# A change to a kernel

A Trainium2 kernel in raw Bass. Each change is traced through the code before it is run; then its result is given, and at the end why.

## The inputs

From the reference program:

~~~python
kernel_name = 'mk_rec_standalone_d1_rec_r8_16dac0'
~~~

The reference program's inputs, by name, type and shape:

~~~text
r_keys: float32 [512, 1024, 64]
r_queries: float32 [512, 64]
L0_rec_W_att: float32 [64, 64]
L0_rec_gru_Wx: float32 [64, 192]
L0_rec_gru_Wh: float32 [64, 192]
L0_rec_gru_b_in: float32 [192]
L0_rec_gru_b_rec: float32 [192]
L0_rec_agru_Wx: float32 [64, 128]
L0_rec_agru_Wh: float32 [64, 128]
L0_rec_agru_b: float32 [128]
~~~

## The kernel

This version passes the check below. Parts that the changes do not touch are left out, as marked.

~~~python
from contextlib import ExitStack
import concourse.bass as bass
from concourse import mybir
F32 = mybir.dt.float32
BF16 = mybir.dt.bfloat16
ALU = mybir.AluOpType
ACT = mybir.ActivationFunctionType
AX_X = mybir.AxisListType.X
P = 128
CHUNK = 4
BODY = 2 * CHUNK
def recurrent_attention_kernel(nc, keys_t, queries_t, weight_columns, bias_columns, agru_b_row, out):
    n_chunks, _, chunk_cols = keys_t.shape
    U = weight_columns.shape[0]
    COLS = chunk_cols // CHUNK
    T = n_chunks * CHUNK
    GC = COLS // 2
    GROUPS = (0, 1)
    HALVES = P // U
    TM = T // P
    BM = HALVES * COLS // P
    assert HALVES == 2 and GC == P and T % BODY == 0
    BODIES = T // BODY
    ROW0 = BODY
    PAIRS, ONES = 32 // BODY, 16 // BODY
    outs_dram = nc.dram_tensor("gru_outputs", (BODIES, 2, P, CHUNK, COLS), F32).ap()
    logits_dram = nc.dram_tensor("logits", (T + ROW0, HALVES, COLS), F32).ap()
    attn_dram = nc.dram_tensor("attention", (HALVES, T, COLS), F32).ap()
# ... lines 29 to 31 left out
    with ExitStack() as ctx:
        def sb(name, shape, dtype=F32):
            return ctx.enter_context(nc.sbuf_tensor(name, shape, dtype))
        def bank(name):
            return ctx.enter_context(nc.psum_tensor(name, [P, 512], F32))
        def sem(name):
            return ctx.enter_context(nc.semaphore(name))
        def sems(name):
            return [sem(f"{name}_{'ab'[g]}") for g in GROUPS]
        PARTS = ((0, slice(0, GC // 2)), (1, slice(GC // 2, GC)))
        def part_sems(name):
            return [[sem(f"{name}_{'ab'[g]}{part}") for part, _ in PARTS] for g in GROUPS]
        weights = sb("weights", [P, 11, U])
        GX_Z, GX_R, GX_H, GH_Z, GH_R, GH_H, AX_R, AX_C, AH_R, AH_C, ATT = range(11)
        BIASES = 6
        B_R, B_Z, B_RH, B_XH, B_AR, B_AC = range(BIASES)
# ... lines 48 to 71 left out
        a_new = sb("a_new", [P, 2, COLS])
        a_kept = sb("a_kept", [P, 2, COLS])
        state = sb("state", [P, 2, COLS])
        r_bank = [bank(f"r_bank_{'ab'[g]}") for g in GROUPS]
        z_bank = [bank(f"z_bank_{'ab'[g]}") for g in GROUPS]
# ... lines 77 to 83 left out
        x_loaded = [sem("x_loaded_0"), sem("x_loaded_1")]
        x_used = sem("x_used")
        h_ready, r_summed, rh_summed, z_summed = sems("h_ready"), sems("r_summed"), sems("rh_summed"), sems("z_summed")
        xr_summed, xz_summed, xh_summed = sems("xr_summed"), sems("xz_summed"), sems("xh_summed")
        r_ready, z_ready, zr_ready = sems("r_ready"), sems("z_ready"), sems("z_rest_ready")
        gated_ready, cand_ready, new_ready = part_sems("gated_ready"), part_sems("cand_ready"), part_sems("new_ready")
        kept_ready, prod_ready = sems("kept_ready"), sems("prod_ready")
        outs_stored = [sem("outs_stored_0"), sem("outs_stored_1")]
        logits_summed, logits_copied, logits_stored = sem("logits_summed"), sem("logits_copied"), sem("logits_stored")
        rows_loaded = [sem("rows_loaded_early"), sem("rows_loaded_last")]
        turned, turned_copied, max_ready = sem("turned"), sem("turned_copied"), sem("max_ready")
# ... lines 95 to 98 left out
        axr_summed, axc_summed, ar_summed, rc_summed = (
            sems(name) for name in ("axr_summed", "axc_summed", "ar_summed", "rc_summed"))
        ar_ready, rest_ready = sems("ar_ready"), sem("rest_ready")
        agated_ready, acand_ready, anew_ready = sems("agated_ready"), sems("acand_ready"), sems("anew_ready")
        s_ready, akept_ready = sems("s_ready"), sems("akept_ready")
        out_stored, table_loaded = sem("out_stored"), sem("table_loaded")
        def gcols(g):
            return slice(g * GC, (g + 1) * GC)
        def hid_part(g):
            return c_bank[g][:, 0:GC]
        def inp_part(g):
            return c_bank[g][:, GC:2 * GC]
        def lanes(half):
            return slice(half * U, (half + 1) * U)
        def h_at(s):
            s = s % BODY
            return h[:, s // CHUNK, s % CHUNK, :]
        def x_at(s):
            s = s % BODY
            return x[:, s // CHUNK, s % CHUNK, :]
        def attn_at(s):
            return attn[:, s // CHUNK, s % CHUNK, :]
        N_WEIGHT_DMAS = HALVES + 1
        N_TURN = TM * BM
        PER_COPY = 4
        N_COPY = N_TURN // PER_COPY
        assert TM == 2 * PER_COPY and BM == 4
        def turn_bank(n):
            return (r_bank + z_bank)[n % 4]
        block = ctx.enter_context(nc.Block())
        @block.sync
        def _(sp):
            def load_x(dram, k, b):
                for half in range(HALVES):
                    rows = lanes(half)
                    src = (dram[k, b, rows] if isinstance(k, int)
                           else dram[bass.ds(k, 1), b, rows].rearrange("a p s c -> (a p) s c"))
                    sp.dma_start(x[lanes(1 - half), b], src).then_inc(x_loaded[b], 16)
            def store_outs(k, b):
                for g in GROUPS:
                    sp.wait_ge(h_ready[g], k * BODY + (CHUNK * (b + 1) + 1))
                dst = (outs_dram[k, b] if isinstance(k, int)
                       else outs_dram[bass.ds(k, 1), b].rearrange("a p s c -> (a p) s c"))
                sp.dma_start(dst, h[:, b]).then_inc(outs_stored[b], 16)
            def store_logits(k):
                sp.wait_ge(logits_copied, k * BODY + BODY)
                for half in range(HALVES):
                    dst = (logit_bodies[k, half] if isinstance(k, int)
                           else logit_bodies[bass.ds(k, 1), half].rearrange("a i c -> (a i) c"))
                    sp.dma_start(dst, logit_rows[half * U:half * U + BODY, :]).then_inc(logits_stored, 16)
            def load_attn(k, b):
                for half in range(HALVES):
                    src = (attn_bodies[k, b, half].rearrange("(a s) c -> a s c", a=1) if isinstance(k, int)
                           else attn_bodies[bass.ds(k, 1), b, half])
                    sp.dma_start(attn[lanes(half), b],
                                 src.broadcast_to((U, CHUNK, COLS))).then_inc(a_loaded[b], 16)
# ... lines 155 to 177 left out
            sp.sem_inc(x_loaded[0], 32)
            def load_rows(m0, m1, part):
                for half in range(HALVES):
                    sp.dma_start(time_rows[:, m0:m1, half * COLS:(half + 1) * COLS],
                                 logits_dram[ROW0 + m0 * P:ROW0 + m1 * P, half].rearrange("(m p) c -> p m c", p=P)
                                 ).then_inc(rows_loaded[part], 16)
            EARLY = (ROW0 + (TM - 1) * P) // BODY
            sp.wait_ge(logits_stored, 32 * (EARLY + 1))
# ... lines 186 to 189 left out
            store_logits(BODIES)
            sp.wait_ge(logits_stored, 32 * (BODIES + 2))
            load_rows(TM - 1, TM, 1)
            for b in range(2):
                sp.wait_ge(outs_stored[b], 16 * (BODIES + 1))
            sp.wait_ge(x_used, T)
            sp.wait_ge(xh_summed[0], T + 1)
            for b in range(2):
                load_x(outs_dram, 0, b)
            for half in range(HALVES):
                sp.wait_ge(back_copied, (half + 1) * BM // HALVES)
                sp.wait_ge(back_copied_late, (half + 1) * BM // HALVES)
                for m0, m1, part in ((0, 1, 0), (1, TM, 1)):
                    sp.dma_start(attn_dram[half, m0 * P:m1 * P].rearrange("(m p) c -> p m c", p=P),
                                 time_rows[:, m0:m1, half * COLS:(half + 1) * COLS]).then_inc(attn_stored[part], 16)
            sp.wait_ge(attn_stored[0], 16 * HALVES)
            for b in range(2):
                load_attn(0, b)
            sp.wait_ge(attn_stored[1], 16 * HALVES)
            with sp.Fori(0, BODIES - 1) as k:
                for b in range(2):
                    sp.wait_ge(x_used, k * BODY + (T + CHUNK * (b + 1)))
                    load_x(outs_dram, k + 1, b)
                    for g in GROUPS:
                        sp.wait_ge(anew_ready[g], k * BODY + (CHUNK * (b + 1) + 1))
                    sp.wait_ge(rest_ready, k * BODY + (CHUNK * (b + 1) + 1))
                    load_attn(k + 1, b)
            for loaded, count in ((x_loaded[0], 2 * BODIES + 1), (a_loaded[0], BODIES)):
                sp.wait_ge(loaded, 32 * count)
                sp.sem_inc(loaded, 32)
            for g in GROUPS:
                sp.wait_ge(s_ready[g], T + 1)
            sp.dma_start(out, state[:, (T - 1) % 2, :]).then_inc(out_stored, 16)
            sp.wait_ge(out_stored, 16)
        @block.gpsimd
        def _(pool):
            nc.gpsimd.memset(ident[:], 0.0).then_inc(id_zeroed, 1)
            pool.wait_ge(id_zeroed, 1)
            nc.gpsimd.affine_select(out=ident[:], in_=ident[:], compare_op=ALU.not_equal, fill=1.0, base=0,
                                    pattern=[[-1, P]], channel_multiplier=1).then_inc(id_ready, 1)
            for g in GROUPS:
                pool.sem_inc(kept_ready[g], 1)
                pool.sem_inc(prod_ready[g], 1)
                nc.gpsimd.memset(a_kept[:, 1, gcols(g)], 0.0).then_inc(akept_ready[g], 1)
            pool.wait_ge(qw_ready, 1)
            def product(s, g):
                nc.gpsimd.tensor_tensor(prod[:, (s - 1) % BODY, gcols(g)], h_at(s - 1)[:, gcols(g)], qw[:, gcols(g)],
                                        ALU.mult).then_inc(prod_ready[g], 1)
            with pool.Fori(0, T, BODY) as t0:
                for s in range(BODY):
                    due = t0 + (s + 2)
                    if s % 4 == 0:
                        summed = t0 + (s + 5)
                    for g in GROUPS:
                        pool.wait_ge(z_ready[g], due)
                        nc.gpsimd.tensor_tensor(kept[:, g], z_gate[:, g], h_at(s - 1)[:, gcols(g)],
                                                ALU.mult).then_inc(kept_ready[g], 1)
                        if g == 0 and s % 4 == 0:
                            pool.wait_ge(logits_summed, summed)
                        product(s, g)
            for g in GROUPS:
                pool.wait_ge(h_ready[g], T + 1)
                product(BODY, g)
            with pool.Fori(0, T, BODY) as t0:
                for s in range(BODY):
                    done, due = t0 + (s + 1), t0 + (s + 2)
                    for g in GROUPS:
                        pool.wait_ge(s_ready[g], done)
                        if g == 0:
                            pool.wait_ge(rest_ready, due)
                        nc.gpsimd.tensor_tensor(a_kept[:, s % 2, gcols(g)], attn_rest[:, s % 2, gcols(g)],
                                                state[:, (s - 1) % 2, gcols(g)], ALU.mult).then_inc(akept_ready[g], 1)
        @block.scalar
        def _(act):
            for g in GROUPS:
                for q in (r_ready[g], z_ready[g], zr_ready[g], ar_ready[g]):
                    act.sem_inc(q, 1)
            act.sem_inc(rest_ready, 1)
            act.wait_ge(consts_ready, 3)
            nc.scalar.activation(r_gate[:, 0, 0:1], prod[:, BODY - 2, 0:1], ACT.Sigmoid).then_inc(table_loaded, 1)
            act.wait_ge(table_loaded, 1)
            def copy_logits(t0):
                act.wait_ge(logits_summed, t0 + (BODY + 2))
                act.wait_ge(logits_stored, t0 * PAIRS + 32)
                nc.scalar.activation(logit_rows[:], logit_bank[:, 0:COLS], ACT.Copy).then_inc(logits_copied, BODY)
            with act.Fori(0, T, BODY) as t0:
                for s in range(BODY):
                    if s == 2:
                        copy_logits(t0)
                    due = t0 + (s + 2)
                    for g in GROUPS:
                        act.wait_ge(r_summed[g], due)
                        nc.scalar.activation(r_gate[:, g], r_bank[g][:, 0:GC], ACT.Sigmoid).then_inc(r_ready[g], 1)
                        act.wait_ge(z_summed[g], due)
                        nc.scalar.activation(z_gate[:, g], z_bank[g][:, 0:GC], ACT.Sigmoid).then_inc(z_ready[g], 1)
                        nc.scalar.activation(z_rest[:, g], z_bank[g][:, 0:GC], ACT.Sigmoid,
                                             scale=-1.0).then_inc(zr_ready[g], 1)
            copy_logits(T)
            for m in range(BM):
                act.wait_ge(stat_ready, m + 1)
                nc.scalar.activation(batch_rows[:, m], batch_rows[:, m], ACT.Exp, bias=softmax_stat[:, 1, m:m + 1],
                                     accum_out=softmax_stat[:, 2, m:m + 1]).then_inc(exp_ready, 1)
            nc.scalar.activation(r_gate[:, 0, 0:1], prod[:, BODY - 2, 0:1], ACT.Sigmoid).then_inc(table_loaded, 1)
            act.wait_ge(table_loaded, 2)
            for m in range(BM):
                act.wait_ge(back, 2 * m + 2)
                nc.scalar.activation(time_rows[:, PER_COPY:, m * P:(m + 1) * P],
                                     turn_bank(2 * m + 1)[:].rearrange("p (k c) -> p k c", k=PER_COPY),
                                     ACT.Copy).then_inc(back_copied_late, 1)
            def rest(s):
                nc.scalar.activation(attn_rest[:, s % 2], attn_at(s % BODY), ACT.Copy, bias=1.0,
                                     scale=-1.0).then_inc(rest_ready, 1)
            act.wait_ge(a_loaded[0], 32)
            rest(0)
            with act.Fori(0, T, BODY) as t0:
                for s in range(BODY):
                    done, due = t0 + (s + 1), t0 + (s + 2)
                    for g in GROUPS:
                        act.wait_ge(ar_summed[g], due)
                        nc.scalar.activation(r_gate[:, g], r_bank[g][:, 0:GC], ACT.Sigmoid).then_inc(ar_ready[g], 1)
                        if g == 0:
                            act.wait_ge(akept_ready[1], done)
                            if (s + 1) % CHUNK == 0:
                                act.wait_ge(a_loaded[(s + 1) // CHUNK % 2], t0 * PAIRS + 32 * (1 + (s + 1) // BODY))
                            rest(s + 1)
        @block.vector
        def _(dve):
# ... lines 317 to 325 left out
            nc.vector.tensor_copy(bias_sum[:, B_RH], bias_raw[:, 5])
            nc.vector.tensor_copy(bias_sum[:, B_XH], bias_raw[:, 2]).then_inc(split_done, 1)
            dve.wait_ge(split_done, 2)
            nc.vector.tensor_copy(bias_part[:, 0], bias_sum[:]).then_inc(split_done, 1)
# ... lines 330 to 337 left out
            dve.wait_ge(qw_summed, 1)
            nc.vector.tensor_copy(qw[:], logit_bank[:, 0:COLS]).then_inc(qw_ready, 1)
            for g in GROUPS:
                for q in (*gated_ready[g], *cand_ready[g], *new_ready[g], agated_ready[g], acand_ready[g]):
                    dve.sem_inc(q, 1)
                nc.vector.memset(h_at(-1)[:, gcols(g)], 0.0).then_inc(h_ready[g], 1)
                nc.vector.memset(a_new[:, 1, gcols(g)], 0.0).then_inc(anew_ready[g], 1)
            nc.vector.memset(state[:, 1, gcols(0)], 0.0).then_inc(s_ready[0], 1)
            def vec_parts(g):
                return vec_bank[:, g * GC:(g + 1) * GC], vec_bank[:, (2 + g) * GC:(3 + g) * GC]
            def gru_gated(due, s, g):
                dve.wait_ge(rh_summed[g], due)
                dve.wait_ge(r_ready[g], due)
                for part, c in PARTS:
                    nc.vector.tensor_tensor(gated[:, g, c], hid_part(g)[:, c], r_gate[:, g, c],
                                            ALU.mult).then_inc(gated_ready[g][part], 1)
            def gru_cand(due, s, g):
                cand, _ = vec_parts(g)
                for part, c in PARTS:
                    dve.wait_ge(gated_ready[g][part], due)
                    nc.vector.tensor_tensor(cand[:, c], inp_part(g)[:, c], gated[:, g, c],
                                            ALU.add).then_inc(cand_ready[g][part], 1)
            def gru_new(due, s, g):
                cand, new = vec_parts(g)
                for part, c in PARTS:
                    dve.wait_ge(cand_ready[g][part], due)
                    if part == 0:
                        dve.wait_ge(zr_ready[g], due)
                    nc.vector.scalar_tensor_tensor(new[:, c], cand[:, c], 0.0, z_rest[:, g, c],
                                                   ALU.max, ALU.mult).then_inc(new_ready[g][part], 1)
            def gru_h(due, stored, s, g):
                _, new = vec_parts(g)
                for part, c in PARTS:
                    dve.wait_ge(new_ready[g][part], due)
                    if part == 0:
                        dve.wait_ge(kept_ready[g], due)
                        if g == 0 and s % CHUNK == 0:
                            dve.wait_ge(outs_stored[s // CHUNK], stored)
                    last = nc.vector.tensor_tensor(h_at(s)[:, gcols(g)][:, c], new[:, c], kept[:, g, c], ALU.add)
                last.then_inc(h_ready[g], 1)
            with dve.Fori(0, T, BODY) as t0:
                stored = t0 * ONES + 16
# ... lines 380 to 386 left out
            for n in range(N_COPY):
# ... lines 388 to 391 left out
                if part == 1:
# ... lines 393 to 395 left out
                    nc.vector.tensor_scalar(softmax_stat[:, 1, m:m + 1], softmax_stat[:, 0, m:m + 1], -1.0, None,
                                            ALU.mult).then_inc(stat_ready, 1)
            for m in range(BM):
                dve.wait_ge(exp_ready, m + 1)
                nc.vector.reciprocal(softmax_stat[:, 3, m:m + 1], softmax_stat[:, 2, m:m + 1]).then_inc(stat_ready, 1)
                dve.wait_ge(stat_ready, BM + m + 1)
                nc.vector.tensor_scalar(batch_rows[:, m], batch_rows[:, m], softmax_stat[:, 3, m:m + 1], None,
                                        ALU.mult).then_inc(probs_ready, 1)
            for m in range(BM):
                dve.wait_ge(back, 2 * m + 1)
                nc.vector.tensor_copy(time_rows[:, 0:PER_COPY, m * P:(m + 1) * P],
                                      turn_bank(2 * m)[:].rearrange("p (k c) -> p k c", k=PER_COPY)
                                      ).then_inc(back_copied, 1)
            def agru_gated(due, s, g):
                dve.wait_ge(ar_ready[g], due)
                dve.wait_ge(rc_summed[g], due)
                nc.vector.tensor_tensor(gated[:, g], hid_part(g), r_gate[:, g], ALU.mult).then_inc(agated_ready[g], 1)
            def agru_cand(due, s, g):
                cand, _ = vec_parts(g)
                dve.wait_ge(agated_ready[g], due)
                dve.wait_ge(axc_summed[g], due)
                nc.vector.tensor_tensor(cand, z_bank[g][:, 0:GC], gated[:, g], ALU.add).then_inc(acand_ready[g], 1)
            def agru_new(due, pairs, s, g):
                cand, _ = vec_parts(g)
                dve.wait_ge(acand_ready[g], due)
                if g == 0 and s % CHUNK == 0:
                    dve.wait_ge(a_loaded[s // CHUNK], pairs)
                nc.vector.scalar_tensor_tensor(a_new[:, s % 2, gcols(g)], cand, 0.0, attn_at(s)[:, gcols(g)],
                                               ALU.max, ALU.mult).then_inc(anew_ready[g], 1)
            def agru_sum(done, s, g):
                dve.wait_ge(akept_ready[g], done)
                dve.wait_ge(anew_ready[g], done)
                nc.vector.tensor_tensor(state[:, s % 2, gcols(g)], a_new[:, s % 2, gcols(g)],
                                        a_kept[:, s % 2, gcols(g)], ALU.add).then_inc(s_ready[g], 1)
            with dve.Fori(0, T, BODY) as t0:
                pairs = t0 * PAIRS + 32
# ... lines 432 to 443 left out
            agru_sum(T + 1, T - 1, 1)
        @block.tensor
        def _(pe):
            def own(dst, w, moving, start, stop):
                for half in range(HALVES):
                    last = nc.tensor.matmul(dst[lanes(half)], weights[lanes(half), w], moving[lanes(half)],
                                            start=start, stop=stop, skip_group_check=True)
                return last
            def from_x(dst, w, moving, start):
                for half in range(HALVES):
                    last = nc.tensor.matmul(dst[lanes(half)], weights[lanes(1 - half), w], moving[lanes(1 - half)],
                                            start=start, stop=False, skip_group_check=True)
                return last
            def add_bias(dst, part, stop=False):
                for half in range(HALVES):
                    last = nc.tensor.matmul(dst[lanes(half)], bias_w[lanes(1 - half), part], ones[lanes(1 - half)],
                                            start=False, stop=stop, skip_group_check=True)
                return last
            def alone():
                pe.wait_ge(consts_ready, 3)
            counts = [pe.alloc_register(f"pe_count_{i}") for i in range(4)]
            def count(i, base, more):
                pe.reg_add(counts[i], base, more)
                return counts[i]
            pe.wait_ge(w_loaded, 16 * N_WEIGHT_DMAS)
            own(logit_bank[:, 0:COLS], ATT, q_t[:], True, True).then_inc(qw_summed, 1)
            for g in GROUPS:
                for q in (r_summed[g], rh_summed[g], z_summed[g], ar_summed[g], rc_summed[g], axc_summed[g]):
# ... lines 472 to 475 left out
            pe.wait_ge(bias_loaded, 16 * 3 * HALVES)
            def gru_x_r(g, s):
                from_x(r_bank[g][:, 0:GC], GX_R, x_at(s)[:, gcols(g)], True)
                add_bias(r_bank[g][:, 0:GC], B_R).then_inc(xr_summed[g], 1)
            def gru_x_z(g, s):
                from_x(z_bank[g][:, 0:GC], GX_Z, x_at(s)[:, gcols(g)], True)
                add_bias(z_bank[g][:, 0:GC], B_Z).then_inc(xz_summed[g], 1)
            def gru_x_h(g, s):
                last = from_x(inp_part(g), GX_H, x_at(s)[:, gcols(g)], True)
                add_bias(inp_part(g), B_XH)
                add_bias(hid_part(g), B_RH).then_inc(xh_summed[g], 1)
                return last
            def logit(i, g, last):
                for half in range(HALVES):
                    mm = nc.tensor.matmul(logit_bank[lanes(half), gcols(g)],
                                          row_sum[lanes(half), BODY - 1 - i:BODY - 1 - i + U],
                                          prod[lanes(half), i, gcols(g)],
                                          start=(i == 0 and g == 0), stop=last, skip_group_check=True)
                return mm
            pe.wait_ge(x_loaded[0], 32)
            gru_x_r(0, 0)
            gru_x_z(0, 0)
            gru_x_h(0, 0)
            with pe.Fori(0, T, BODY) as t0:
                soon, full = count(0, t0, 1), count(2, t0, BODY)
                for s in range(BODY):
                    due, soon = soon, count((s + 1) % 2, t0, s + 2)
                    for g in GROUPS:
                        hs = h_at(s - 1)[:, gcols(g)]
                        o, n, due_o = 1 - g, s + g, (due, soon)[g]
                        next_chunk = g == 1 and n % CHUNK == 0
                        if next_chunk:
                            loads = count(3, t0 * PAIRS, (n // BODY + 1) * 32)
                        i = (s - 2) % BODY
                        alone()
                        if next_chunk:
                            pe.wait_ge(x_loaded[n // CHUNK % 2], loads)
                        if s == 2 and g == 0:
                            pe.wait_ge(logits_copied, full)
                        pe.wait_ge(prod_ready[g], due)
                        pe.wait_ge(xr_summed[g], due)
                        pe.wait_ge(xz_summed[g], due)
                        pe.wait_ge(r_ready[o], due_o)
                        pe.wait_ge(h_ready[g], due)
                        own(r_bank[g][:, 0:GC], GH_R, hs, False, True).then_inc(r_summed[g], 1)
                        gru_x_r(o, n)
                        own(z_bank[g][:, 0:GC], GH_Z, hs, False, True).then_inc(z_summed[g], 1)
                        alone()
                        pe.wait_ge(zr_ready[o], due_o)
                        pe.wait_ge(xh_summed[g], due)
                        own(hid_part(g), GH_H, hs, False, True).then_inc(rh_summed[g], 1)
                        gru_x_z(o, n)
                        mm = logit(i, g, i == BODY - 1)
                        if g == 1:
                            mm.then_inc(logits_summed, 1)
                        alone()
                        pe.wait_ge(cand_ready[o][1], due_o)
                        last = gru_x_h(o, n)
                        if g == 0 and s % CHUNK == CHUNK - 1:
                            last.then_inc(x_used, CHUNK)
            for i in (BODY - 2, BODY - 1):
                for g in GROUPS:
                    pe.wait_ge(prod_ready[g], T + i - (BODY - 3))
                    mm = logit(i, g, i == BODY - 1)
                mm.then_inc(logits_summed, 1)
            pe.wait_ge(id_ready, 1)
            pe.wait_ge(xh_summed[0], T + 1)
            for g in GROUPS:
                pe.wait_ge(zr_ready[g], T + 1)
            for n in range(N_COPY):
                part, m = n // BM, n % BM
                if m == 0:
                    pe.wait_ge(rows_loaded[part], 16 * HALVES)
                if n >= 4:
                    pe.wait_ge(turned_copied, n - 3)
                for k in range(PER_COPY):
                    last = nc.tensor.transpose(turn_bank(n)[:, k * P:(k + 1) * P],
                                               time_rows[:, part * PER_COPY + k, m * P:(m + 1) * P], ident[:])
                last.then_inc(turned, 1)
            for n in range(N_COPY):
                m, part = n // 2, n % 2
                pe.wait_ge(probs_ready, m + 1)
                if n >= 4:
                    pe.wait_ge((back_copied, back_copied_late)[part], m - 1)
                for k in range(PER_COPY):
                    last = nc.tensor.transpose(turn_bank(n)[:, k * P:(k + 1) * P],
# ... lines 562 to 566 left out
            def agru_x_r(g, s):
                from_x(r_bank[g][:, 0:GC], AX_R, x_at(s)[:, gcols(g)], True)
                add_bias(r_bank[g][:, 0:GC], B_AR).then_inc(axr_summed[g], 1)
            def agru_x_c(g, s):
                last = from_x(z_bank[g][:, 0:GC], AX_C, x_at(s)[:, gcols(g)], True)
                add_bias(z_bank[g][:, 0:GC], B_AC, stop=True).then_inc(axc_summed[g], 1)
                return last
            def from_kept(g, s):
                return a_kept[:, (s - 1) % 2, gcols(g)]
            pe.wait_ge(x_loaded[0], 32 * (BODIES + 2))
            agru_x_r(0, 0)
            agru_x_c(0, 0)
            pe.wait_ge(akept_ready[0], 1)
            own(c_bank[0][:, 0:GC], AH_C, from_kept(0, 0), True, False)
            pe.wait_ge(axr_summed[0], 1)
            own(r_bank[0][:, 0:GC], AH_R, from_kept(0, 0), False, False)
            with pe.Fori(0, T, BODY) as t0:
                soon = count(0, t0, 1)
                for s in range(BODY):
                    due, soon = soon, count((s + 1) % 2, t0, s + 2)
                    for g in GROUPS:
                        ns = a_new[:, (s - 1) % 2, gcols(g)]
                        o, n, due_o = 1 - g, s + g, (due, soon)[g]
                        next_chunk = g == 1 and n % CHUNK == 0
                        if next_chunk:
                            loads = count(3, t0 * PAIRS, 32 * (BODIES + 1 + 2 * (n // BODY)))
                        alone()
                        if next_chunk:
                            pe.wait_ge(x_loaded[n // CHUNK % 2], loads)
                        pe.wait_ge(ar_ready[o], due_o)
                        pe.wait_ge(anew_ready[g], due)
                        own(r_bank[g][:, 0:GC], AH_R, ns, False, True).then_inc(ar_summed[g], 1)
                        agru_x_r(o, n)
                        own(hid_part(g), AH_C, ns, False, True).then_inc(rc_summed[g], 1)
                        alone()
                        pe.wait_ge(axr_summed[o], due_o)
                        pe.wait_ge(agated_ready[o], due_o)
                        pe.wait_ge(akept_ready[o], due_o)
                        own(hid_part(o), AH_C, from_kept(o, n), True, False)
                        own(r_bank[o][:, 0:GC], AH_R, from_kept(o, n), False, False)
                        alone()
                        pe.wait_ge(acand_ready[o], due_o)
                        last = agru_x_c(o, n)
                        if g == 0 and s % CHUNK == CHUNK - 1:
                            last.then_inc(x_used, CHUNK)
def kernel(r_keys, r_queries, L0_rec_W_att, L0_rec_gru_Wx, L0_rec_gru_Wh, L0_rec_gru_b_in, L0_rec_gru_b_rec,
           L0_rec_agru_Wx, L0_rec_agru_Wh, L0_rec_agru_b):
# ... lines 614 to 616 left out
    B, T, E = r_keys.shape
    half = B // 2
    keys = np.asarray(r_keys).reshape(2, half, T // CHUNK, CHUNK, E)
    arrays = {
# ... lines 621 to 626 left out
        "agru_b_row": np.tile(np.asarray(L0_rec_agru_b).reshape(1, 2, 1, E), (1, 1, 2, 1)).reshape(1, 2, 2 * E),
# ... lines 628 to 630 left out
    args = [nc.dram_tensor(f"in_{k}", v.shape, F32, kind="ExternalInput").ap() for k, v in arrays.items()]
    out = nc.dram_tensor("out_state", (2 * E, half), F32, kind="ExternalOutput").ap()
# ... lines 633 to 637 left out
~~~

## The check

Each version is built for the chip and then run in the instruction-level simulator with its race detector on. The run must end, and the outputs must be finite and agree with the reference within bounds. A version can fail by a data race, a semaphore race, a deadlock, NaN or inf, wrong values, a read of memory that it has not written, or a refusal by the build. The simulator fills memory that was never written with NaN and refuses most reads of bytes that still belong to an earlier tile. The race detector takes semaphore waits and drains, with what follows from them, as order. Queue order serves between TensorE's matmuls and transposes, except in the row-tile case below; on another engine it does not order a compute instruction's write after an earlier compute instruction's read, whatever the distance. It also counts as data races, when nothing orders them, two engines on one PSUM bank and 32-partition quadrant, reads included; two matmuls from different row tiles of one tiling mode into one bank and quadrant; and two Pool instructions in which different Q7 cores both read or both write the same 16 partitions, the cores being counted from each operand's start partition. A wait on an engine's compute instruction covers its earlier compute instructions. Most reads of SBUF or PSUM bytes last written under another tensor's name are refused, padding included.

## Change 1, to the kernel above

~~~diff
--- before.py
+++ after.py
@@ -88,6 +88,7 @@
         r_ready, z_ready, zr_ready = sems("r_ready"), sems("z_ready"), sems("z_rest_ready")
         gated_ready, cand_ready, new_ready = part_sems("gated_ready"), part_sems("cand_ready"), part_sems("new_ready")
         kept_ready, prod_ready = sems("kept_ready"), sems("prod_ready")
+        h_last, x_last = sems("h_last"), sem("x_last")
         outs_stored = [sem("outs_stored_0"), sem("outs_stored_1")]
         logits_summed, logits_copied, logits_stored = sem("logits_summed"), sem("logits_copied"), sem("logits_stored")
         rows_loaded = [sem("rows_loaded_early"), sem("rows_loaded_last")]
@@ -99,9 +100,14 @@
         axr_summed, axc_summed, ar_summed, rc_summed = (
             sems(name) for name in ("axr_summed", "axc_summed", "ar_summed", "rc_summed"))
         ar_ready, rest_ready = sems("ar_ready"), sem("rest_ready")
-        agated_ready, acand_ready, anew_ready = sems("agated_ready"), sems("acand_ready"), sems("anew_ready")
+        agated_ready, acand_ready = sems("agated_ready"), sems("acand_ready")
+        anew_ready = [[sem(f"anew_ready_{'ab'[g]}{parity}") for parity in range(2)] for g in GROUPS]
         s_ready, akept_ready = sems("s_ready"), sems("akept_ready")
         out_stored, table_loaded = sem("out_stored"), sem("table_loaded")
+        FIRST = BODY + 1
+        def seen_by_pe(s, g):
+            return s + 2 if g == 0 else (s + 1 if s else FIRST)
+        ANEW = [s // 2 + 1 + s % 2 for s in range(BODY)]
         def gcols(g):
             return slice(g * GC, (g + 1) * GC)
         def hid_part(g):
@@ -136,7 +142,10 @@
                     sp.dma_start(x[lanes(1 - half), b], src).then_inc(x_loaded[b], 16)
             def store_outs(k, b):
                 for g in GROUPS:
-                    sp.wait_ge(h_ready[g], k * BODY + (CHUNK * (b + 1) + 1))
+                    if isinstance(k, int) and b == 1:
+                        sp.wait_ge(h_last[g], 1)
+                    else:
+                        sp.wait_ge(z_summed[g], k * BODY + (CHUNK * (b + 1) + 2))
                 dst = (outs_dram[k, b] if isinstance(k, int)
                        else outs_dram[bass.ds(k, 1), b].rearrange("a p s c -> (a p) s c"))
                 sp.dma_start(dst, h[:, b]).then_inc(outs_stored[b], 16)
@@ -193,7 +202,7 @@
             for b in range(2):
                 sp.wait_ge(outs_stored[b], 16 * (BODIES + 1))
             sp.wait_ge(x_used, T)
-            sp.wait_ge(xh_summed[0], T + 1)
+            sp.wait_ge(x_last, 1)
             for b in range(2):
                 load_x(outs_dram, 0, b)
             for half in range(HALVES):
@@ -211,7 +220,7 @@
                     sp.wait_ge(x_used, k * BODY + (T + CHUNK * (b + 1)))
                     load_x(outs_dram, k + 1, b)
                     for g in GROUPS:
-                        sp.wait_ge(anew_ready[g], k * BODY + (CHUNK * (b + 1) + 1))
+                        sp.wait_ge(s_ready[g], k * BODY + (CHUNK * (b + 1) + 1))
                     sp.wait_ge(rest_ready, k * BODY + (CHUNK * (b + 1) + 1))
                     load_attn(k + 1, b)
             for loaded, count in ((x_loaded[0], 2 * BODIES + 1), (a_loaded[0], BODIES)):
@@ -248,7 +257,7 @@
                             pool.wait_ge(logits_summed, summed)
                         product(s, g)
             for g in GROUPS:
-                pool.wait_ge(h_ready[g], T + 1)
+                pool.wait_ge(h_last[g], 1)
                 product(BODY, g)
             with pool.Fori(0, T, BODY) as t0:
                 for s in range(BODY):
@@ -262,8 +271,9 @@
         @block.scalar
         def _(act):
             for g in GROUPS:
-                for q in (r_ready[g], z_ready[g], zr_ready[g], ar_ready[g]):
-                    act.sem_inc(q, 1)
+                act.sem_inc(z_ready[g], 1)
+                for q in (r_ready[g], zr_ready[g], ar_ready[g]):
+                    act.sem_inc(q, FIRST)
             act.sem_inc(rest_ready, 1)
             act.wait_ge(consts_ready, 3)
             nc.scalar.activation(r_gate[:, 0, 0:1], prod[:, BODY - 2, 0:1], ACT.Sigmoid).then_inc(table_loaded, 1)
@@ -338,16 +348,24 @@
             dve.wait_ge(qw_summed, 1)
             nc.vector.tensor_copy(qw[:], logit_bank[:, 0:COLS]).then_inc(qw_ready, 1)
             for g in GROUPS:
-                for q in (*gated_ready[g], *cand_ready[g], *new_ready[g], agated_ready[g], acand_ready[g]):
+                for q in (*gated_ready[g], cand_ready[g][0], *new_ready[g], agated_ready[g]):
                     dve.sem_inc(q, 1)
+                for q in (cand_ready[g][1], acand_ready[g]):
+                    dve.sem_inc(q, FIRST)
                 nc.vector.memset(h_at(-1)[:, gcols(g)], 0.0).then_inc(h_ready[g], 1)
-                nc.vector.memset(a_new[:, 1, gcols(g)], 0.0).then_inc(anew_ready[g], 1)
+                nc.vector.memset(a_new[:, 1, gcols(g)], 0.0).then_inc(anew_ready[g][1], 1)
+                dve.sem_inc(anew_ready[g][1], BODY // 2)
+                if g == 1:
+                    dve.sem_inc(anew_ready[g][0], BODY // 2)
             nc.vector.memset(state[:, 1, gcols(0)], 0.0).then_inc(s_ready[0], 1)
             def vec_parts(g):
                 return vec_bank[:, g * GC:(g + 1) * GC], vec_bank[:, (2 + g) * GC:(3 + g) * GC]
             def gru_gated(due, s, g):
                 dve.wait_ge(rh_summed[g], due)
-                dve.wait_ge(r_ready[g], due)
+                if s == 0:
+                    dve.wait_ge(r_summed[g], due)
+                    dve.wait_ge(z_summed[g], due)
+                dve.wait_ge(r_ready[g], s + 2)
                 for part, c in PARTS:
                     nc.vector.tensor_tensor(gated[:, g, c], hid_part(g)[:, c], r_gate[:, g, c],
                                             ALU.mult).then_inc(gated_ready[g][part], 1)
@@ -360,9 +378,9 @@
             def gru_new(due, s, g):
                 cand, new = vec_parts(g)
                 for part, c in PARTS:
-                    dve.wait_ge(cand_ready[g][part], due)
+                    dve.wait_ge(cand_ready[g][part], (due, s + 2)[part])
                     if part == 0:
-                        dve.wait_ge(zr_ready[g], due)
+                        dve.wait_ge(zr_ready[g], s + 2)
                     nc.vector.scalar_tensor_tensor(new[:, c], cand[:, c], 0.0, z_rest[:, g, c],
                                                    ALU.max, ALU.mult).then_inc(new_ready[g][part], 1)
             def gru_h(due, stored, s, g):
@@ -407,7 +425,7 @@
                                       turn_bank(2 * m)[:].rearrange("p (k c) -> p k c", k=PER_COPY)
                                       ).then_inc(back_copied, 1)
             def agru_gated(due, s, g):
-                dve.wait_ge(ar_ready[g], due)
+                dve.wait_ge(ar_ready[g], s + 2)
                 dve.wait_ge(rc_summed[g], due)
                 nc.vector.tensor_tensor(gated[:, g], hid_part(g), r_gate[:, g], ALU.mult).then_inc(agated_ready[g], 1)
             def agru_cand(due, s, g):
@@ -417,14 +435,14 @@
                 nc.vector.tensor_tensor(cand, z_bank[g][:, 0:GC], gated[:, g], ALU.add).then_inc(acand_ready[g], 1)
             def agru_new(due, pairs, s, g):
                 cand, _ = vec_parts(g)
-                dve.wait_ge(acand_ready[g], due)
+                dve.wait_ge(acand_ready[g], s + 2)
                 if g == 0 and s % CHUNK == 0:
                     dve.wait_ge(a_loaded[s // CHUNK], pairs)
                 nc.vector.scalar_tensor_tensor(a_new[:, s % 2, gcols(g)], cand, 0.0, attn_at(s)[:, gcols(g)],
-                                               ALU.max, ALU.mult).then_inc(anew_ready[g], 1)
+                                               ALU.max, ALU.mult).then_inc(anew_ready[g][s % 2], 1)
             def agru_sum(done, s, g):
                 dve.wait_ge(akept_ready[g], done)
-                dve.wait_ge(anew_ready[g], done)
+                dve.wait_ge(anew_ready[g][s % 2], ANEW[s % BODY])
                 nc.vector.tensor_tensor(state[:, s % 2, gcols(g)], a_new[:, s % 2, gcols(g)],
                                         a_kept[:, s % 2, gcols(g)], ALU.add).then_inc(s_ready[g], 1)
             with dve.Fori(0, T, BODY) as t0:
@@ -444,13 +462,17 @@
             agru_sum(T + 1, T - 1, 1)
         @block.tensor
         def _(pe):
-            def own(dst, w, moving, start, stop):
+            def own(dst, w, moving, start, stop, taken=None):
                 for half in range(HALVES):
                     last = nc.tensor.matmul(dst[lanes(half)], weights[lanes(half), w], moving[lanes(half)],
                                             start=start, stop=stop, skip_group_check=True)
+                    if half == 0 and taken:
+                        last.then_inc(*taken)
                 return last
-            def from_x(dst, w, moving, start):
-                for half in range(HALVES):
+            def from_x(dst, w, moving, start, then=None):
+                for half in range(HALVES):
+                    if half == 1 and then:
+                        pe.wait_ge(*then)
                     last = nc.tensor.matmul(dst[lanes(half)], weights[lanes(1 - half), w], moving[lanes(1 - half)],
                                             start=start, stop=False, skip_group_check=True)
                 return last
@@ -480,68 +502,77 @@
             def gru_x_z(g, s):
                 from_x(z_bank[g][:, 0:GC], GX_Z, x_at(s)[:, gcols(g)], True)
                 add_bias(z_bank[g][:, 0:GC], B_Z).then_inc(xz_summed[g], 1)
-            def gru_x_h(g, s):
-                last = from_x(inp_part(g), GX_H, x_at(s)[:, gcols(g)], True)
-                add_bias(inp_part(g), B_XH)
+            def gru_x_h(g, s, then=None, taken=None):
+                last = from_x(inp_part(g), GX_H, x_at(s)[:, gcols(g)], True, then)
+                mm = add_bias(inp_part(g), B_XH)
+                if taken:
+                    mm.then_inc(*taken)
                 add_bias(hid_part(g), B_RH).then_inc(xh_summed[g], 1)
                 return last
-            def logit(i, g, last):
+            def logit(i, g, last, taken=None):
                 for half in range(HALVES):
                     mm = nc.tensor.matmul(logit_bank[lanes(half), gcols(g)],
                                           row_sum[lanes(half), BODY - 1 - i:BODY - 1 - i + U],
                                           prod[lanes(half), i, gcols(g)],
                                           start=(i == 0 and g == 0), stop=last, skip_group_check=True)
+                    if half == 0 and taken:
+                        mm.then_inc(*taken)
                 return mm
             pe.wait_ge(x_loaded[0], 32)
             gru_x_r(0, 0)
             gru_x_z(0, 0)
             gru_x_h(0, 0)
+            pe.wait_ge(xr_summed[0], 1)
+            for g in GROUPS:
+                for q in (r_ready[g], zr_ready[g], cand_ready[g][1], ar_ready[g], acand_ready[g]):
+                    pe.wait_ge(q, FIRST)
+                pe.wait_ge(anew_ready[g][1], BODY // 2 + 1)
+            pe.wait_ge(anew_ready[1][0], BODY // 2)
             with pe.Fori(0, T, BODY) as t0:
-                soon, full = count(0, t0, 1), count(2, t0, BODY)
-                for s in range(BODY):
-                    due, soon = soon, count((s + 1) % 2, t0, s + 2)
+                full, loads = count(0, t0, BODY), [count(1, t0 * PAIRS, 32), count(2, t0 * PAIRS, 64)]
+                for s in range(BODY):
                     for g in GROUPS:
                         hs = h_at(s - 1)[:, gcols(g)]
-                        o, n, due_o = 1 - g, s + g, (due, soon)[g]
-                        next_chunk = g == 1 and n % CHUNK == 0
-                        if next_chunk:
-                            loads = count(3, t0 * PAIRS, (n // BODY + 1) * 32)
-                        i = (s - 2) % BODY
-                        alone()
-                        if next_chunk:
-                            pe.wait_ge(x_loaded[n // CHUNK % 2], loads)
+                        o, n, i = 1 - g, s + g, (s - 2) % BODY
+                        first, final = s == 0, s == BODY - 1
+                        pe.wait_ge(h_ready[g], s + 1)
+                        taken = (r_ready[g], -BODY) if first else (h_ready[g], -BODY) if final else None
+                        own(r_bank[g][:, 0:GC], GH_R, hs, False, True, taken).then_inc(r_summed[g], 1)
+                        pe.wait_ge(r_ready[o], seen_by_pe(s, o))
+                        if g == 1 and n % CHUNK == 0:
+                            pe.wait_ge(x_loaded[n // CHUNK % 2], loads[n // BODY])
+                        gru_x_r(o, n)
+                        pe.wait_ge(xz_summed[g], s + 1)
+                        taken = (zr_ready[g], -BODY) if first else (xz_summed[g], -BODY) if final else None
+                        own(z_bank[g][:, 0:GC], GH_Z, hs, False, True, taken).then_inc(z_summed[g], 1)
+                        pe.wait_ge(xh_summed[g], s + 1)
+                        taken = (cand_ready[g][1], -BODY) if first else (xh_summed[g], -BODY) if final else None
+                        own(hid_part(g), GH_H, hs, False, True, taken).then_inc(rh_summed[g], 1)
+                        pe.wait_ge(zr_ready[o], seen_by_pe(s, o))
+                        gru_x_z(o, n)
+                        pe.wait_ge(prod_ready[g], s + 1)
                         if s == 2 and g == 0:
                             pe.wait_ge(logits_copied, full)
-                        pe.wait_ge(prod_ready[g], due)
-                        pe.wait_ge(xr_summed[g], due)
-                        pe.wait_ge(xz_summed[g], due)
-                        pe.wait_ge(r_ready[o], due_o)
-                        pe.wait_ge(h_ready[g], due)
-                        own(r_bank[g][:, 0:GC], GH_R, hs, False, True).then_inc(r_summed[g], 1)
-                        gru_x_r(o, n)
-                        own(z_bank[g][:, 0:GC], GH_Z, hs, False, True).then_inc(z_summed[g], 1)
-                        alone()
-                        pe.wait_ge(zr_ready[o], due_o)
-                        pe.wait_ge(xh_summed[g], due)
-                        own(hid_part(g), GH_H, hs, False, True).then_inc(rh_summed[g], 1)
-                        gru_x_z(o, n)
-                        mm = logit(i, g, i == BODY - 1)
+                        mm = logit(i, g, i == BODY - 1, (prod_ready[g], -BODY) if final else None)
                         if g == 1:
                             mm.then_inc(logits_summed, 1)
-                        alone()
-                        pe.wait_ge(cand_ready[o][1], due_o)
-                        last = gru_x_h(o, n)
+                        pe.wait_ge(cand_ready[o][1], seen_by_pe(s, o))
+                        last = gru_x_h(o, n, (xr_summed[o], n + 1), (xr_summed[o], -BODY) if final else None)
                         if g == 0 and s % CHUNK == CHUNK - 1:
                             last.then_inc(x_used, CHUNK)
+            pe.wait_ge(xh_summed[0], 1)
+            pe.sem_inc(x_last, 1)
+            for g in GROUPS:
+                pe.wait_ge(h_ready[g], 1)
+                pe.sem_inc(h_last[g], 1)
             for i in (BODY - 2, BODY - 1):
                 for g in GROUPS:
-                    pe.wait_ge(prod_ready[g], T + i - (BODY - 3))
+                    pe.wait_ge(prod_ready[g], i - (BODY - 3))
                     mm = logit(i, g, i == BODY - 1)
                 mm.then_inc(logits_summed, 1)
             pe.wait_ge(id_ready, 1)
-            pe.wait_ge(xh_summed[0], T + 1)
-            for g in GROUPS:
-                pe.wait_ge(zr_ready[g], T + 1)
+            for g in GROUPS:
+                pe.wait_ge(zr_ready[g], FIRST)
             for n in range(N_COPY):
                 part, m = n // BM, n % BM
                 if m == 0:
@@ -582,30 +613,32 @@
             own(r_bank[0][:, 0:GC], AH_R, from_kept(0, 0), False, False)
             with pe.Fori(0, T, BODY) as t0:
                 soon = count(0, t0, 1)
+                loads = [count(2, t0 * PAIRS, 32 * (BODIES + 1)), count(3, t0 * PAIRS, 32 * (BODIES + 3))]
                 for s in range(BODY):
                     due, soon = soon, count((s + 1) % 2, t0, s + 2)
                     for g in GROUPS:
                         ns = a_new[:, (s - 1) % 2, gcols(g)]
                         o, n, due_o = 1 - g, s + g, (due, soon)[g]
-                        next_chunk = g == 1 and n % CHUNK == 0
-                        if next_chunk:
-                            loads = count(3, t0 * PAIRS, 32 * (BODIES + 1 + 2 * (n // BODY)))
+                        first, final = s == 0, s == BODY - 1
+                        pe.wait_ge(anew_ready[g][(s - 1) % 2], ANEW[s - 1])
+                        own(r_bank[g][:, 0:GC], AH_R, ns, False, True,
+                            (ar_ready[g], -BODY) if first else None).then_inc(ar_summed[g], 1)
+                        pe.wait_ge(ar_ready[o], seen_by_pe(s, o))
+                        if g == 1 and n % CHUNK == 0:
+                            pe.wait_ge(x_loaded[n // CHUNK % 2], loads[n // BODY])
+                        agru_x_r(o, n)
+                        own(hid_part(g), AH_C, ns, False, True,
+                            (acand_ready[g], -BODY) if first else None).then_inc(rc_summed[g], 1)
                         alone()
-                        if next_chunk:
-                            pe.wait_ge(x_loaded[n // CHUNK % 2], loads)
-                        pe.wait_ge(ar_ready[o], due_o)
-                        pe.wait_ge(anew_ready[g], due)
-                        own(r_bank[g][:, 0:GC], AH_R, ns, False, True).then_inc(ar_summed[g], 1)
-                        agru_x_r(o, n)
-                        own(hid_part(g), AH_C, ns, False, True).then_inc(rc_summed[g], 1)
-                        alone()
-                        pe.wait_ge(axr_summed[o], due_o)
                         pe.wait_ge(agated_ready[o], due_o)
                         pe.wait_ge(akept_ready[o], due_o)
-                        own(hid_part(o), AH_C, from_kept(o, n), True, False)
-                        own(r_bank[o][:, 0:GC], AH_R, from_kept(o, n), False, False)
-                        alone()
-                        pe.wait_ge(acand_ready[o], due_o)
+                        seen = (n - 2) % BODY
+                        taken = (anew_ready[o][seen % 2], -(BODY // 2)) if seen in (BODY - 2, BODY - 1) else None
+                        own(hid_part(o), AH_C, from_kept(o, n), True, False, taken)
+                        pe.wait_ge(axr_summed[o], n + 1)
+                        own(r_bank[o][:, 0:GC], AH_R, from_kept(o, n), False, False,
+                            (axr_summed[o], -BODY) if final else None)
+                        pe.wait_ge(acand_ready[o], seen_by_pe(s, o))
                         last = agru_x_c(o, n)
                         if g == 0 and s % CHUNK == CHUNK - 1:
                             last.then_inc(x_used, CHUNK)
~~~

### Trace

1. Hunks in order.
- New sems `h_last`, `x_last`; `anew_ready` becomes a sem per group and parity; helpers `FIRST` = 9, `seen_by_pe`, `ANEW` = [1,2,2,3,3,4,4,5].
- SP: `store_outs` waits on `z_summed` or `h_last`; the x reload waits on `x_last`; the attention load waits on `s_ready`.
- Pool: the last product waits on `h_last`.
- ACT: `r_ready`, `zr_ready`, `ar_ready` start at 9.
- DVE: `cand_ready[g][1]`, `acand_ready` start at 9; `anew_ready` is seeded; waits use `s + 2`; `gru_gated` gains two waits at s = 0.
- PE: `own`, `from_x`, `gru_x_h`, `logit` can carry a decrement or a wait; both loops use counts that wrap by -8 (or -4).

2. `r_ready`, GRU loop. The value starts at 9. At (s=0, g=0) half 0 of `own(r_bank...)` gives 1, and half 1 raises `r_summed`, so ACT's increment to 2 follows the decrement. At (7,1) PE waits for `seen_by_pe(7,0)` = 9; the next body again takes 9 to 1. Could PE at (0,1) meet `r_ready[0] >= 2` with the old 9? Inside `gru_x_h(1,0)` it has waited on `xr_summed[1]`, raised by matmuls issued after the decrementing one. The Trainium skill's TensorE page says matmuls complete in program order, so the decrement has landed.

3. Could DVE meet `r_ready[g] >= s + 2` at s = 0 with the old 9? `if s == 0: dve.wait_ge(r_summed[g], due)` stands before that wait, and `r_summed` follows the decrement. DVE's old wait for 9 at s = 7 precedes its `h_ready` increment, which PE awaits before decrementing. The `z_summed` wait beside it does the same for `zr_ready`, and `rh_summed` for `cand_ready[g][1]`.

4. PE's own stale reads of `zr_ready[0]` and `cand_ready[0][1]` at (0,1): `xz_summed[1] >= 1` comes from `gru_x_z(1,0)`, issued after both decrementing matmuls of (0,0). At (1,0), `xz_summed[0] >= 2` covers those of (0,1).

5. `h_ready`: the memset gives 1; at s = 7 PE waits for 8 and takes 8, and DVE's h(7) brings 1 back after `r_summed`. `xz_summed[0]` and `xh_summed[0]` go 8, 0, then 1 from n = 8; group 1 goes 8, 0, then 1 at (0,0). `xr_summed[0]` goes 9 to 1, and `xr_summed[1]` 8 to 0. The waits between on `cand_ready`, `zr_ready` and `xh_summed` put each decrement before the next wait on its count.

6. Row tiles: does `own(r_bank[g])` still follow `gru_x_r(g)`, which uses the other row tile? The wait on `xr_summed[o]` in the preceding `gru_x_h` gives it, and `pe.wait_ge(xr_summed[0], 1)` serves the first trip.

7. `prod_ready`: at s = 7 PE waits for 8 and subtracts 8, while Pool's product of step 7 may add before or after. Only PE waits on it. At (0,g), `>= 1` after the decrement needs Pool's increment in either order; `xh_summed` waits show the decrement landed. After the loop 1 and 2 are right. Counts hold, though increment and decrement are mutually unordered.

8. `store_outs(k,0)` waits for k*8+6, the z sum of s = 4, which follows h(3). `b == 1` waits for k*8+10, step 0 of the next body; `gru_h` needs that store only at s = 4, so the printed waits form no cycle. The calls are left out. `x_last` and `h_last` follow the final `xh_summed[0]` and `h_ready` waits.

9. `anew_ready`: group 0 starts at 0 and 5, group 1 at 4 and 5. Decrements of 4 fall at (0,0) for [1][0], (0,1) for [0][1], (1,0) for [1][1], and (7,1) for [0][0]. Parity 1 goes 5, 1, up to 5; parity 0 goes 4, 0, up to 4, matching `ANEW`. The `akept_ready` wait before each decrement covers, through Pool's `s_ready` wait, the sum that read the old count. The next sum of that parity follows an `rc_summed` wait later than the decrement. `axr_summed` waits cover PE's own next reads. Sound.

10. `axr_summed`: [0] ends at 9 and goes to 1, [1] ends at 8 and goes to 0; the other group's `axr_summed` wait covers each decrement. The from-kept `own` still follows its bias matmuls.

11. `ar_ready`: it starts at 9, and `own(r_bank[g]..., (ar_ready[g], -BODY) if first ...)` takes it to 1 at (0,g). PE's wait at (0,1) for 2 is covered by `axr_summed[1]` at (0,0). What about DVE? `agru_gated` reads:
`dve.wait_ge(ar_ready[g], s + 2)`
`dve.wait_ge(rc_summed[g], due)`.
At s = 0 the threshold is 2 and the old value is 9. The wait that proves the decrement, `rc_summed`, comes second, and no `s == 0` guard like that of `gru_gated` exists.

12. First trip: ACT's `sem_inc(q, FIRST)` set 9 long before. Nothing printed holds DVE until PE's first AH_R matmul of the loop, and nothing holds that matmul until DVE has passed the wait: PE's wait before it at (0,0), on `anew_ready[0][1]`, is met by seeds. So the wait can be met by the seed 9, or, after the decrement, by ACT's new increment to 2. Later bodies repeat this: PE's decrement at (0,0) follows `anew_ready[0][1] >= 5`, a product of step 7, and DVE may then reach `agru_gated` of step 0 with 9 still standing. Lines 432 to 443, which hold the call order, are left out; the printed function has no guard.

13. Consequence: with the wait passed early, `rc_summed` admits the multiplication after `own(hid_part(g), AH_C, ...)`. `rc_summed` says nothing of ACT's Sigmoid into `r_gate[:, g]`, which only follows `ar_summed`. So DVE could read `r_gate` while ACT writes it. That data race is downstream; the unordered decrement against the wait on `ar_ready` comes earlier, at the matmul before `agru_x_r`.

14. `acand_ready`: DVE's wait for `s + 2` in `agru_new` follows its `rc_summed` wait, raised by half 1 after the decrement on half 0. PE's stale read at (0,1) is covered by `axr_summed[0] >= 2`. This one closes.

15. Weighing: the GRU loop's wrapping counts hold, with `prod_ready` the only oddity and of the same kind if it counts at all. The attention loop's `ar_ready` wait at s = 0 can be met by the previous body's count, and PE's decrement is unordered with it on every schedule. The forecast is a semaphore race there, ahead of the `r_gate` data race it opens.

Verdict before the run: it fails with a semaphore race (chance of passing: 6 in 100).

### Result

The version failed with a semaphore race.

~~~text
SemaphoreRace: PE (I-1953) decrements semaphore 180:ar_ready_a from 9 to 1 and is not ordered after DVE (I-1073)'s wait for it >= 2, which this update can make false again: on hardware the wait may pass before that, after it, or never.
~~~

## Trying a fix

Steps 11 and 12 found it: I-1953 is PE's decrement on `own(r_bank[0]...)` at s = 0, 9 to 1 on `ar_ready_a`, and I-1073 is DVE's `ar_ready` wait for s + 2 = 2. DVE must first see `ar_summed`, raised by the next matmul.

~~~diff
--- before.py
+++ after.py
@@ -426,4 +426,6 @@
                                       ).then_inc(back_copied, 1)
             def agru_gated(due, s, g):
+                if s == 0:
+                    dve.wait_ge(ar_summed[g], due)
                 dve.wait_ge(ar_ready[g], s + 2)
                 dve.wait_ge(rc_summed[g], due)
~~~

At s = 0 the new wait puts the decrement before DVE's wait for 2, in both groups, so only ACT's new increment can meet it and the `r_gate` race goes too. ACT already waits for the same `ar_summed` count before that increment, so no new cycle arises. The remaining risk is another wrapping count, such as `anew_ready` or `prod_ready`, that this message hid; the trace found those sound. Chance of passing: 88 in 100.

The patched version passed the check.

The pass confirms that the guard puts DVE's s = 0 wait after the decrement; the patched version was not run on a chip. It cures the fault in both groups and keeps the wrapping counts. It gives up no overlap, since `rc_summed`, awaited before the same multiplication, comes from later matmuls. Moving the `rc_summed` wait ahead of `ar_ready` should serve too, untested. That `due` on DVE equals ACT's count rests on left-out calls.

## Why change 1 failed

The rule comes from the message: an update that can make a wait false must be ordered with that wait. Before the change `ar_ready[g]` only rose and DVE waited for the rising `due`, so no update could falsify the wait and no old count could meet it.

A chip could be harmed (not run): an early pass leaves DVE's read of `r_gate` unordered with ACT's Sigmoid, which follows `ar_summed`, while `rc_summed` says nothing of that Sigmoid. The message's "never" looks unlikely here, since ACT's later increment restores the count DVE waits for.

The trace in hindsight. The trace's forecast was right, and steps 11 and 12 decided it. The result does not settle which trip raised the message, and step 12 marks the left-out call order. Step 8's z-sum counts rest on the left-out seeds of `z_summed`. The `r_gate` race of step 13 is not in the patched version, where the `ar_summed` wait makes the `ar_ready` wait mean ACT's new increment. Step 7's unordered `prod_ready` increment and decrement remain in the patched version, so the checker does not object to them.

To carry over. When a rising semaphore count is changed to one that is decremented each body, check for every waiter, on every engine, that its last wait before the wrap has passed before the decrement, and that its first wait after the wrap comes behind something that proves the decrement; a proof one line later is too late.
